# A change to a kernel

A Trainium2 kernel in raw Bass. Each change is traced through the code before it is run; then its result is given, and at the end why.

## The inputs

From the reference program:

~~~python
kernel_name = 'mk_audio_tower_d1_tok_audfeat512_r4_aff45f'
~~~

The reference program's inputs, by name, type and shape:

~~~text
x: float32 [32, 256, 64]
L0_tok_W: float32 [128, 320]
L0_tok_b: float32 [128]
L0_tok_gamma: float32 [128]
L0_tok_beta: float32 [128]
L0_attn_qkv_w: float32 [128, 384]
L0_attn_qkv_b: float32 [384]
L0_attn_rpb: float32 [16, 25]
L0_attn_proj_w: float32 [128, 128]
L0_attn_proj_b: float32 [128]
L0_ffn_Wg: float32 [128, 8]
L0_ffn_bg: float32 [8]
L0_ffn_W1: float32 [8, 128, 512]
L0_ffn_b1: float32 [8, 512]
L0_ffn_W2: float32 [8, 512, 128]
L0_ffn_b2: float32 [8, 128]
~~~

## The kernel

This version passes the check below. Parts that the changes do not touch are left out, as marked.

~~~python
import concourse.bass as bass
from concourse import mybir
from concourse.alu_op_type import AluOpType as ALU
from contextlib import ExitStack
F32 = mybir.dt.float32
F16 = mybir.dt.float16
I32 = mybir.dt.int32
ACT = mybir.ActivationFunctionType
AX = mybir.AxisListType
B, S, D = 32, 256, 64
TAPS = 5
L = S - TAPS + 1
C = 128
# ... lines 14 to 17 left out
NE, FF = 8, 512
FC = FF // C
# ... lines 20 to 22 left out
CT = CB * L
NC = B // CB
TT = 126
TPC = CT // TT
NT = NC * TPC
SUB = 63
NG = CT // SUB
# ... lines 30 to 35 left out
TOP = 2
BLK = 384
SPT = BLK // 128
NB = (TOP * NTOK + NE * (BLK - 1)) // BLK
REGION = NTOK + BLK
# ... lines 41 to 44 left out
XSCALE = 64.0
WSCALE = 64.0
# ... lines 47 to 53 left out
ALONE = NC - 4
GATED = [(c, c + 1) for c in range(0, ALONE, 2)] + [(c,) for c in range(ALONE, NC)]
# ... lines 56 to 61 stand in the diff
TILE_BUF = [c % 4 if c < 8 else c % 2 for c in range(NC)]
UNDER_PV = KS
POOL_ADDS = {c: (0, 1) for c in range(NC)} | {NC - 2: (0,), NC - 1: ()}
# ... lines 65 to 79 stand in the diff
        row *= n
    return bass.AP(tensor=t[:].tensor, offset=offset + part0 * row, ap=[[row, parts], *[list(d) for d in dims]])
def tower(nc, x, tok_W, tok_b, tok_gamma, tok_beta, qkv_w, qkv_b, rpb, proj_w, proj_b,
          Wg, bg, W1, b1, W2, b2, out):
    ctx = ExitStack()
    with ctx:
        def sb(name, shape, dt=F32):
            return ctx.enter_context(nc.sbuf_tensor(name, shape, dt))
        def sem(name):
            return ctx.enter_context(nc.semaphore(name))
        ident = sb("ident", [128, 128])
# ... lines 91 to 102 left out
        wg_sb = sb("wg_sb", [C, NE])
# ... lines 104 to 111 left out
        before = sb("before", [TT, TT], F16)
        ones16 = sb("ones16", [TT, TT], F16)
# ... lines 114 to 150 left out
        gxT = sb("gxT", [C, CT])
# ... lines 152 to 161 left out
        xrow = [[sb(f"xrow{j}_{i}", [TT, TPC, ROW]) for i in range(3)] +
                [view(pool_mem, TT, 4 * FF + j * TPC * ROW, [ROW, TPC], [1, ROW])] for j in range(TOP)]
        lg = sb("lg", [TT, GTILES, NE])
# ... lines 165 to 173 left out
        counted = sb("counted", [TT, NGR + 1, NE], F16)
        fresh = sb("fresh", [TT, NE], F16)
        weight = sb("weight", [TT, TOP, NT])
        tb_id = sb("tb_id", [SEGS, NB])
        tb_upto = sb("tb_upto", [SEGS, SEGS])
        tb_expert = sb("tb_expert", [1, SEGS])
        tb_m = sb("tb_m", [SEGS, 2])
# ... lines 181 to 198 stand in the diff
        halves1 = view(qk[1], C, 0, [1, NW // 2]).bitcast(F16)
        w1_hi, w1_lo, w2_hi, w2_lo = (h.rearrange("c (e f) -> c e f", e=NE) for h in (
            halves0[:, 0:NW], halves0[:, NW:2 * NW], halves0[:, 2 * NW:3 * NW], halves1))
        xb = [view(pool_mem, 128, i * SPT * ROW, [ROW, SPT], [1, ROW]) for i in range(4)]
        xh, xl = ([view(t, C, i * BLK // 2, [1, BLK // 2]).bitcast(F16) for i in range(2)] for t in (q_copy, xnT[0]))
        FB = FC * BLK
        act32 = [view(chan, C, i * FB, [1, FB]) for i in range(2)]
        act_hi = [view(chan, C, 2 * FB + i * FB, [1, FB // 2]).bitcast(F16) for i in range(2)]
        act_lo = [view(chan, C, 2 * FB + i * FB + FB // 2, [1, FB // 2]).bitcast(F16) for i in range(2)]
# ... lines 208 to 213 left out
        banks = ctx.enter_context(nc.psum_tensor("banks", [128, 8 * 512], F32))
        bank = [banks[:, 512 * i:512 * i + 512] for i in range(8)]
# ... lines 216 to 251 left out
        s_v = sem("s_v")
# ... lines 253 to 256 left out
        s_sc = sem("s_sc")
# ... lines 258 to 262 left out
        s_pv = sem("s_pv")
# ... lines 264 to 266 left out
        s_res = sem("s_res")
# ... lines 268 to 280 left out
        s_gxT = sem("s_gxT")
        s_lg = sem("s_lg")
        s_lgb = sem("s_lgb")
        s_rank = sem("s_rank")
        s_slot = sem("s_slot")
        s_scat = [sem(f"s_scat{i}") for i in range(4)]
# ... lines 287 to 293 stand in the diff
        s_wld = [sem(f"s_wld{i}") for i in range(WBUF)]
# ... lines 295 to 298 left out
        s_whalves = sem("s_whalves")
        s_xb = [sem(f"s_xb{i}") for i in range(4)]
        s_row = [sem(f"s_row{i}") for i in range(2)]
        s_xbT = sem("s_xbT")
        s_xh = sem("s_xh")
        s_xl = sem("s_xl")
        s_ids = sem("s_ids")
        s_h = sem("s_h")
        s_gelu = sem("s_gelu")
        s_hi32 = sem("s_hi32")
        s_act_hi = sem("s_act_hi")
        s_split = sem("s_split")
        s_y = sem("s_y")
        s_ev = sem("s_ev")
# ... lines 313 to 320 left out
        def wait(eng, semaphore, value):
            if isinstance(value, int) and value <= 0:
                return
            eng.wait_ge(semaphore, value)
# ... lines 325 to 334 left out
        def wait_alone(eng, semaphore, value):
            wait(eng, semaphore, value)
            if not isinstance(value, int):
                eng.sem_inc(s_passed, 1)
# ... lines 339 to 363 left out
        def chan_cols(c):
            return chan[:, bass.ds(c * CT, CT)]
        x_flat = x.rearrange("b s d -> (b s) d")
# ... lines 367 to 377 stand in the diff
        ADDS = len(STEPS)
        SUMS = (0, 1, 8, 9, 12)
        SMS = 5
# ... lines 381 to 384 left out
        def _(sp):
# ... lines 386 to 443 left out
            sp.dma_start(halves0[:, :].rearrange("c (h n) -> c h n", h=3),
                         w_halves[0:3].rearrange("h c e f -> c h (e f)")).then_inc(s_whalves, 16)
            sp.dma_start(halves1[:, :], w_halves[3].rearrange("c e f -> c (e f)")).then_inc(s_whalves, 16)
            sp.wait_ge(s_gconst, N_GCONST)
# ... lines 448 to 469 stand in the diff
                                 ).then_inc(s_xb[n % 4], 16)
            def fetch(c):
                u, n = c % 4, min(NEEDED[c], NB)
# ... lines 473 to 499 left out
        def _(pool):
# ... lines 501 to 590 left out
            def attention(c, par, inside):
# ... lines 592 to 595 left out
                if inside(-3) and c - 3 < ALONE:
# ... lines 597 to 603 stand in the diff
# ... lines 604 to 621 left out
        def _(pe):
# ... lines 623 to 720 left out
            def spread(c, between):
# ... lines 722 to 740 left out
                pe.wait_ge(s_sc, SMS * c + SMS)
                for g in range(NG):
                    if g > 1:
# ... lines 744 to 778 stand in the diff
                nc.tensor.matmul(t, ones16[:, :], counted[:, i, :], start=True, stop=False)
                for a in range(TPC):
                    ins = nc.tensor.matmul(t, ones16[:, :], chosen[:, a, :], start=False, stop=(a == TPC - 1))
# ... lines 782 to 792 stand in the diff
                        pe.wait_ge(s_add_dve, added_by_dve(c, b))
                    for t in range(2 * b, 2 * b + 2):
                        dst = bank[6][0:TT, C * t:C * t + C]
                        for j in SUMS:
                            nc.tensor.matmul(dst, pv[:, CT * j + TT * t:CT * j + TT * t + TT], proj_sb[:, :],
# ... lines 798 to 827 stand in the diff
                    nc.tensor.matmul(r[:, t:n, :], ones16[:, :], chosen[:, 0:n - t, :], start=False, stop=False)
# ... lines 829 to 844 stand in the diff
                    spread(c, between)
                else:
                    for g in range(NG):
# ... lines 848 to 857 stand in the diff
# ... lines 858 to 879 left out
# ... lines 880 to 929 stand in the diff
                    inner(b, u % 2, held["inner"])
                if inside(-1):
# ... lines 932 to 942 stand in the diff
            act.wait_ge(s_wT, 1)
            nc.scalar.activation(w_tap[:, 0:2, :].rearrange("p a o -> p (a o)"), bank[7][:, 0:256], ACT.Copy,
                                 scale=WSCALE)
# ... lines 946 to 1018 left out
            def deviations_again(g):
# ... lines 1020 to 1022 left out
                nc.scalar.activation(grstd[g % 2][:, :], gln[:, :], ACT.Exp, scale=-0.5).then_inc(s_grstd, 1)
            def token_rows(g):
# ... lines 1025 to 1030 stand in the diff
                    if j == 0:
# ... lines 1032 to 1035 left out
                ins.then_inc(s_rows, 1)
# ... lines 1037 to 1043 stand in the diff
                nc.scalar.copy(xnT[n % 2][:, :], bank[0][:, 0:CT]).then_inc(s_xnT, 1)
# ... lines 1045 to 1064 left out
            def keep_values(n):
# ... lines 1066 to 1071 stand in the diff
                nc.scalar.activation(pr[:, 0:n, :], lg[:, 0:n, :], ACT.Exp).then_inc(s_gexp, 1)
            def attention(c, par, inside):
# ... lines 1074 to 1078 left out
                if inside(3) and c + 3 > 1:
# ... lines 1080 to 1086 stand in the diff
                if c - 1 in ENDS_WITH:
# ... lines 1088 to 1146 left out
            over_chunks(attention)
# ... lines 1148 to 1158 stand in the diff
                    e = nc.scalar.value_load(tab_e[0:1, bass.ds(b, 1)], min_val=0, max_val=NE - 1)
                    wait(act, s_split, FC * (b - 1))
# ... lines 1161 to 1189 left out
        def _(dve):
# ... lines 1191 to 1215 left out
            for n in range(HALF):
                V.tensor_copy(bias[0:32, 0:HALF - n, n], rel_bias[0:32, KS + HALF:KS + 2 * HALF - n]
# ... lines 1218 to 1223 stand in the diff
            dve.wait_ge(s_bias_half, 2 * HALF + 2)
            V.tensor_tensor(bias_lo[:, :, :], bias[:, :, :], bias_hi[:, :, :], ALU.subtract).then_inc(s_bias_half, 1)
# ... lines 1226 to 1337 left out
                return view(t, TT, 0, [1, n], [0, NE])
# ... lines 1339 to 1345 stand in the diff
                dve.wait_ge(s_lgb, GATED[i][-1] + 1)
                V.tensor_reduce(gm[:, 0:n], lg[:, 0:n, :], AX.X, ALU.max).then_inc(s_g, 1)
# ... lines 1348 to 1374 left out
            def second_pick(group, i):
# ... lines 1376 to 1386 left out
                elif i == 4:
                    ins = V.tensor_tensor(h, ranks_of(n), per_tile(gm, n), ALU.is_equal)
                elif i == 5:
                    ins = V.tensor_tensor(chosen[:, 0:n, :], hot[:, 0, 0:n, :], h, ALU.add)
                else:
                    ins = V.tensor_tensor(weight[:, 1, t0:t0 + n], gs[:, 0:n], weight[:, 0, t0:t0 + n], ALU.mult)
                ins.then_inc(s_g, 1)
            def slot_step(group, i):
                n = tiles_of(group)
# ... lines 1396 to 1402 stand in the diff
                    V.tensor_tensor(hit[:, :, 0:n, :].rearrange("p j t e -> p j (t e)"),
                                    hot[:, :, 0:n, :].rearrange("p j t e -> p j (t e)"),
                                    view(slot, TT, 0, [0, TOP], [1, n * NE]), ALU.mult).then_inc(s_slot, 1)
# ... lines 1406 to 1416 left out
                elif i == 5:
# ... lines 1418 to 1420 left out
                    V.tensor_copy(idx[group % 4][:, :, 0:n], pos[:, :, 0:n]).then_inc(s_slot, 1)
            n = [0]
            def step(ins):
# ... lines 1424 to 1483 stand in the diff
                        dve.wait_ge(s_lnst, NC)
                        variances(1, rest)
                    if c == 0 and g == 6:
# ... lines 1487 to 1507 stand in the diff
                if inside(-1):
# ... lines 1509 to 1513 left out
                if gated is not None:
                    gate_sum(gated)
                    gate_reciprocal(gated)
# ... lines 1517 to 1526 stand in the diff
# ... lines 1527 to 1539 left out
                if gated is not None and c != NC - 1:
                    for i in range(7):
# ... lines 1542 to 1547 stand in the diff
# ... lines 1548 to 1567 left out
            def result_rows(b, buf):
                if b >= 4:
# ... lines 1570 to 1579 stand in the diff
                                None, ALU.mult).then_inc(s_hi32, 1)
# ... lines 1581 to 1595 left out
            def experts(b, u, inside):
# ... lines 1597 to 1601 left out
                if inside(0):
                    result_rows(b, u % 4)
                    for (c, j), at in ADDED_AT.items():
                        if at == b:
                            add_result(c, j)
# ... lines 1607 to 1613 stand in the diff
                    upper(b, u % 2, 3)
# ... lines 1615 to 1627 stand in the diff
                first, second = (comb[c % 4][:, j, :].rearrange("p (t c) -> p t c", t=TPC) for j in range(TOP))
                rows = tile_rows(tokens, c)
                done = LATE[0] + 2 * i
# ... lines 1631 to 1656 left out
~~~

## The check

Each version is built for the chip and then run in the instruction-level simulator with its race detector on. The run must end, and the outputs must be finite and agree with the reference within bounds. A version can fail by a data race, a semaphore race, a deadlock, NaN or inf, wrong values, a read of memory that it has not written, or a refusal by the build. The simulator fills memory that was never written with NaN and refuses most reads of bytes that still belong to an earlier tile. The race detector takes semaphore waits and drains, with what follows from them, as order. Queue order serves between TensorE's matmuls and transposes, except in the row-tile case below; on another engine it does not order a compute instruction's write after an earlier compute instruction's read, whatever the distance. It also counts as data races, when nothing orders them, two engines on one PSUM bank and 32-partition quadrant, reads included; two matmuls from different row tiles of one tiling mode into one bank and quadrant; and two Pool instructions in which different Q7 cores both read or both write the same 16 partitions, the cores being counted from each operand's start partition. A wait on an engine's compute instruction covers its earlier compute instructions. Most reads of SBUF or PSUM bytes last written under another tensor's name are refused, padding included.

## Change 1, to the kernel above

~~~diff
--- before.py
+++ after.py
@@ -56,6 +56,9 @@
 GATE_OF = {c: i for i, cs in enumerate(GATED) for c in cs}
 ENDS_WITH = {cs[-1]: i for i, cs in enumerate(GATED)}
 GTILES = 2 * TPC
+GT_BANK = [5 if g == NC - 1 else 0 for g in range(NC)]
+LG_BANK = [5 if g >= NC - 2 else 0 for g in range(NC)]
+RANK_BANK = [{NC - 2: 7, NC - 1: 6}.get(cs[0], 3) for cs in GATED]
 Q_BANK = {n: 5 if n == 1 else 1 for n in range(NC)}
 V_BANK = {n: 4 if n < 2 else 1 for n in range(NC)}
 TILE_BANK = [4 + c % 4 if c < 8 else 6 + c % 2 for c in range(NC)]
@@ -65,15 +68,16 @@
 NGR = len(GATED)
 SEGS = NGR * NE
 EARLY = 8
-KNOWN = GATE_OF[NC - 3] + 1
-LEVELS = (NC - 5, NC - 4, NC - 3)
-NEEDED = [(TOP * CT * (GATED[GATE_OF[c]][-1] + 1) + NE * (BLK - 1)) // BLK for c in range(NC)]
+KNOWN = GATE_OF[ALONE - 1] + 1
+SENT_KNOWN, SENT_ALL = 1, 2
+NEEDED = [max((TOP * CT * (GATED[GATE_OF[c]][-1] + 1) + NE * (BLK - 1)) // BLK, EARLY + NE) for c in range(NC)]
 FETCH_AT = [n + 6 + c % 2 for c, n in enumerate(NEEDED)]
 STORE_AT = [FETCH_AT[c] + 5 + c % 2 for c in range(NC)]
 LATE = [c for c in range(NC) if STORE_AT[c] > NB + 2]
 SCALED_AT = {(c, j): FETCH_AT[c] - 1 + c % 2 + j for c in range(NC) if c not in LATE for j in range(TOP)}
 ADDED_AT = {cj: at + 1 for cj, at in SCALED_AT.items()}
 ROUND_UP = 2.0 ** 23
+ROUND_SIGNED = 1.5 * 2.0 ** 23
 def view(t, parts, offset, *dims, part0=0):
     row = 1
     for n in t.shape[1:]:
@@ -181,18 +185,18 @@
         tb_new = sb("tb_new", [SEGS, 1])
         tb_end = sb("tb_end", [SEGS, 1])
         tb_start = sb("tb_start", [SEGS, 1])
-        tb_vals = sb("tb_vals", [SEGS, 6])
-        tb_counts = sb("tb_counts", [TT, len(LEVELS), KNOWN * NE], F16)
-        tb_full = sb("tb_full", [SEGS, len(LEVELS)])
-        tb_late = sb("tb_late", [1, len(LEVELS), EARLY])
-        tb_need = sb("tb_need", [1, EARLY])
+        tb_vals = sb("tb_vals", [SEGS, 3])
+        tb_each = sb("tb_each", [KNOWN * NE, NE])
+        tb_same = sb("tb_same", [KNOWN * NE, SEGS])
+        tb_taken = sb("tb_taken", [KNOWN * NE, 1])
+        tb_gone = sb("tb_gone", [SEGS, 1])
         tb_has = sb("tb_has", [SEGS, NB])
         tb_e = sb("tb_e", [1, NB])
         tb_u = sb("tb_u", [1, NB])
         tab_e = sb("tab_e", [1, NB], I32)
-        tab_row = sb("tab_row", [1, NB, 2], I32)
+        tab_row = sb("tab_row", [1, NB], I32)
         gelu_table = sb("gelu_table", [1, 1])
-        first_row = [sb(f"first_row{i}", [1, 2], I32) for i in range(2)]
+        first_row = [sb(f"first_row{i}", [1, 1], I32) for i in range(2)]
         tab_pad = sb("tab_pad", [1, NE], I32)
         NW = NE * FF
         halves0 = view(qk[0], C, 0, [1, 3 * NW // 2]).bitcast(F16)
@@ -287,7 +291,7 @@
         s_total = sem("s_total")
         s_table = sem("s_table")
         s_tab_pad = sem("s_tab_pad")
-        s_tb_counts = sem("s_tb_counts")
+        s_same = sem("s_same")
         s_level = sem("s_level")
         s_pads = sem("s_pads")
         s_pad_last = sem("s_pad_last")
@@ -367,11 +371,14 @@
         out_flat = out.rearrange("b t c -> (b t) c")
         N_PAR = 5
         N_GCONST = 25
-        EARLY_NEW, EARLY_HAS, TABLE_EARLY = 8, 14, 22
-        REST_NEW, REST_HAS, TABLE = 5, 10, 22 + 15
-        RANKS = 320
+        EARLY_NEW, EARLY_HAS, TABLE_EARLY = 5, 10, 16
+        REST_NEW, REST_HAS, TABLE = 6, 12, 16 + 17
+        EARLY_AT, EARLY_ROWS = 448, 456
+        RANKS = 448
         GS = 15
         SLS = 6
+        def X_BANK(b):
+            return 2 if b == 0 else 4
         ROUTES = 16 * TOP * TPC
         ACT_HI = (1, 2)
         STEPS = ((0, 4, 4), (8, 10, 2), (0, 2, 2))
@@ -448,22 +455,19 @@
             sp.dma_start(slots[NE * REGION:NE * REGION + BLK, :].rearrange("(k p) c -> p k c", p=128), pad[:, :, :]
                          ).then_inc(s_pad_last, 16)
             sp.wait_ge(s_table, TABLE_EARLY)
+            sp.wait_ge(s_level, SENT_KNOWN)
             def load_block(b, u, inside):
                 if inside(3):
                     n = b + 3
                     if n == EARLY:
                         sp.wait_ge(s_table, TABLE)
-                    width = 2 if n < EARLY else 1
-                    sp.dma_start(first_row[n % 2][:, 0:width], tab_row[0:1, n, 0:width]).then_inc(s_row[n % 2], 16)
+                    sp.dma_start(first_row[n % 2][:, :], tab_row[0:1, n:n + 1]).then_inc(s_row[n % 2], 16)
                 if inside(2):
                     n = b + 2
                     sp.wait_ge(s_row[n % 2], 16 * (n // 2) + 16)
                     row = nc.sync.value_load(first_row[n % 2][0:1, 0:1], min_val=0, max_val=NE * REGION)
-                    if n < EARLY:
-                        level = nc.sync.value_load(first_row[n % 2][0:1, 1:2], min_val=1, max_val=len(LEVELS) + 1)
-                        wait_alone(sp, s_level, level)
-                    elif n == EARLY:
-                        sp.wait_ge(s_level, len(LEVELS) + 1)
+                    if n == EARLY:
+                        sp.wait_ge(s_level, SENT_ALL)
                     wait(sp, s_xbT, n - 3)
                     wait(sp, s_ids, n - 3)
                     sp.dma_start(xb[n % 4][:, :, :], slots[bass.ds(row, BLK), :].rearrange("(k p) c -> p k c", p=128)
@@ -597,7 +601,7 @@
                     send(c - 3)
                 if inside(-2) and c - 2 >= ALONE:
                     send(c - 2)
-                    if c - 3 in LEVELS:
+                    if c - 3 == ALONE - 1:
                         landed(c - 3)
             for i in range(NC):
                 split_weight(i)
@@ -744,35 +748,49 @@
                         upper_half(g)
                     half(g, p_lo, False).then_inc(s_px, 1)
                     between(g)
-            def table_counts(groups):
-                n = NE * groups
-                pe.wait_ge(s_slot, SLS * groups)
-                if groups == KNOWN:
-                    pe.wait_ge(s_tb_counts, 1)
-                else:
-                    pe.wait_ge(s_table, TABLE_EARLY)
-                    pe.wait_ge(s_tab_pad, 1)
+            def early_counts():
+                n = NE * KNOWN
+                pe.wait_ge(s_slot, SLS * KNOWN)
+                pe.wait_ge(s_v, NC)
                 for col, upto in enumerate((1, 0)):
-                    nc.tensor.matmul(bank[7][0:n, col:col + 1],
-                                     counted[:, upto:upto + groups, :].rearrange("p i e -> p (i e)"), ones16[:, 0:1],
+                    nc.tensor.matmul(bank[1][0:n, EARLY_AT + col:EARLY_AT + col + 1],
+                                     counted[:, upto:upto + KNOWN, :].rearrange("p i e -> p (i e)"), ones16[:, 0:1],
                                      start=True, stop=True)
-                if groups == KNOWN:
-                    for i in range(len(LEVELS)):
-                        nc.tensor.matmul(bank[7][0:n, 4 + i:5 + i], tb_counts[:, i, :], ones16[:, 0:1], start=True, stop=True)
-                nc.tensor.matmul(bank[7][0:n, 2:3], tb_expert[:, 0:n], ident[0:1, 0:1], start=True, stop=True
+                nc.tensor.matmul(bank[1][0:n, EARLY_AT + 2:EARLY_AT + 3], tb_expert[:, 0:n], ident[0:1, 0:1],
+                                 start=True, stop=True).then_inc(s_total, 1)
+            def early_ends():
+                n = NE * KNOWN
+                pe.wait_ge(s_table, EARLY_NEW)
+                nc.tensor.matmul(bank[1][0:n, EARLY_AT + 3:EARLY_AT + 4], tb_upto[0:n, 0:n], tb_new[0:n, :],
+                                 start=True, stop=True).then_inc(s_total, 1)
+            def early_rows():
+                n = NE * KNOWN
+                pe.wait_ge(s_table, EARLY_HAS)
+                for j in range(2):
+                    ins = nc.tensor.matmul(bank[1][0:1, EARLY_ROWS + EARLY * j:EARLY_ROWS + EARLY * j + EARLY],
+                                           tb_vals[0:n, j:j + 1], tb_has[0:n, 0:EARLY], start=True, stop=True)
+                ins.then_inc(s_total, 1)
+            def rest_counts():
+                pe.wait_ge(s_slot, SLS * NGR)
+                pe.wait_ge(s_table, TABLE_EARLY)
+                pe.wait_ge(s_same, 2)
+                pe.wait_ge(s_tab_pad, 1)
+                for col, upto in enumerate((1, 0)):
+                    nc.tensor.matmul(bank[7][0:SEGS, col:col + 1],
+                                     counted[:, upto:upto + NGR, :].rearrange("p i e -> p (i e)"), ones16[:, 0:1],
+                                     start=True, stop=True)
+                nc.tensor.matmul(bank[7][0:SEGS, 4:5], tb_same[:, :], tb_taken[:, :], start=True, stop=True)
+                nc.tensor.matmul(bank[7][0:SEGS, 2:3], tb_expert[:, :], ident[0:1, 0:1], start=True, stop=True
                                  ).then_inc(s_total, 1)
-            def table_ends(groups, done):
-                n = NE * groups
-                pe.wait_ge(s_table, done)
-                nc.tensor.matmul(bank[7][0:n, 3:4], tb_upto[0:n, 0:n], tb_new[0:n, :], start=True, stop=True
+            def rest_ends():
+                pe.wait_ge(s_table, TABLE_EARLY + REST_NEW)
+                nc.tensor.matmul(bank[7][0:SEGS, 3:4], tb_upto[:, :], tb_new[:, :], start=True, stop=True
                                  ).then_inc(s_total, 1)
-            def table_rows(groups, done):
-                n = NE * groups
-                lo, hi = (0, EARLY) if groups == KNOWN else (EARLY, NB)
-                pe.wait_ge(s_table, done)
-                for j in range(6 if groups == KNOWN else 3):
-                    ins = nc.tensor.matmul(bank[7][0:1, 64 * (j + 1) + lo:64 * (j + 1) + hi], tb_vals[0:n, j:j + 1],
-                                           tb_has[0:n, lo:hi], start=True, stop=True)
+            def rest_rows():
+                pe.wait_ge(s_table, TABLE_EARLY + REST_HAS)
+                for j in range(3):
+                    ins = nc.tensor.matmul(bank[7][0:1, 64 * (j + 1) + EARLY:64 * (j + 1) + NB], tb_vals[:, j:j + 1],
+                                           tb_has[:, EARLY:NB], start=True, stop=True)
                 ins.then_inc(s_total, 1)
             def totals(i):
                 t = bank[7][0:TT, NE:2 * NE]
@@ -782,11 +800,7 @@
                 ins.then_inc(s_total, 1)
             def project(c):
                 pe.wait_ge(s_pv, NG * c + NG)
-                if c == NC - 1:
-                    table_counts(KNOWN)
                 for b in range(CB):
-                    if c == NC - 1 and b == 1:
-                        table_ends(KNOWN, EARLY_NEW)
                     if b in POOL_ADDS[c]:
                         pe.wait_ge(s_add, added_by_pool(c, b))
                     else:
@@ -798,30 +812,35 @@
                                              start=(j == SUMS[0]), stop=False)
                         ins = nc.tensor.matmul(dst, add_rows[:, :], tokens[:, c * TPC + t, :], start=False, stop=True)
                     ins.then_inc(s_proj, 1)
-                if c == NC - 1:
-                    table_rows(KNOWN, EARLY_HAS)
             def gate_transposes(g, tiles):
                 if tiles[0] == 0:
                     pe.wait_ge(s_xrow, g + 1)
                     pe.wait_ge(s_xnT, min(g + 5, NC))
                     wait(pe, s_lgb, g)
                 for t in tiles:
-                    ins = nc.tensor.transpose(bank[0][:, TT * t:TT * t + TT], xrow[0][g % 4][:, t, 0:C],
+                    ins = nc.tensor.transpose(bank[GT_BANK[g]][:, TT * t:TT * t + TT], xrow[0][g % 4][:, t, 0:C],
                                               ident[0:TT, 0:TT])
                 if tiles[-1] == TPC - 1:
                     ins.then_inc(s_gT, 1)
             def gate_logits(g):
                 pe.wait_ge(s_gxT, g + 1)
+                wait(pe, s_lgb, g)
+                if g == NC - 2:
+                    pe.wait_ge(s_pv, NG * NC)
                 for t in range(TPC):
-                    ins = nc.tensor.matmul(bank[0][0:TT, NE * t:NE * t + NE], gxT[:, TT * t:TT * t + TT], wg_sb[:, :],
+                    ins = nc.tensor.matmul(bank[LG_BANK[g]][0:TT, NE * t:NE * t + NE], gxT[:, TT * t:TT * t + TT], wg_sb[:, :],
                                            start=True, stop=True)
                 ins.then_inc(s_lg, 1)
             def ranks(i, first):
                 n = tiles_of(i)
-                r = bank[3][0:TT, RANKS:RANKS + n * NE].rearrange("p (t e) -> p t e", t=n)
+                r = bank[RANK_BANK[i]][0:TT, RANKS:RANKS + n * NE].rearrange("p (t e) -> p t e", t=n)
                 if first:
                     pe.wait_ge(s_g, GS * i + GS - 1)
                     wait(pe, s_slot, SLS * i)
+                    if RANK_BANK[i] == 7:
+                        pe.wait_ge(s_pv, NG * NC)
+                    elif RANK_BANK[i] == 6:
+                        pe.wait_ge(s_res, NC)
                     pe.wait_ge(s_sc, SMS * min(GATED[i][-1] + 3, NC))
                     nc.tensor.matmul(r, before[:, :], chosen[:, 0:n, :], start=True, stop=False)
                 for t in range(1, n // 2) if first else range(n // 2, n):
@@ -829,16 +848,60 @@
                 if not first:
                     nc.tensor.matmul(r, ones16[:, :], view(counted, TT, NE * i, [0, n], [1, NE]), start=False, stop=True
                                      ).then_inc(s_rank, 1)
+            def block_transposes(b, buf):
+                pe.wait_ge(s_xb[buf], 4 * (b - buf) + 16)
+                wait(pe, s_xl, b)
+                if b == 0:
+                    pe.wait_ge(s_sc, SMS * NC)
+                for t in range(SPT):
+                    ins = nc.tensor.transpose(bank[X_BANK(b)][:, 128 * t:128 * t + 128], xb[buf][:, t, 0:C], ident[:, :])
+                ins.then_inc(s_xbT, 1)
+            def inner(b, par, e):
+                pe.wait_ge(s_xl, b + 1)
+                for i in range(FC):
+                    if b == 0 and i == FC - 1:
+                        pe.wait_ge(s_slot, SLS * (NGR - 3) + 1)
+                    wait(pe, s_gelu, FC * (b - 1) + i + 1)
+                    of_expert = (slice(None), bass.ds(e, 1), slice(C * i, C * i + C))
+                    hi, lo = (w[of_expert].rearrange("p a c -> p (a c)") for w in (w1_hi, w1_lo))
+                    dst = bank[i][:, 0:BLK]
+                    nc.tensor.matmul(dst, hi, xh[par][:, :], start=True, stop=False)
+                    nc.tensor.matmul(dst, hi, xl[par][:, :], start=False, stop=False)
+                    nc.tensor.matmul(dst, lo, xh[par][:, :], start=False, stop=True
+                                     ).then_inc(s_h, 1)
+            def outer(b, par, e):
+                pe.wait_ge(s_split, FC * b + FC)
+                wait(pe, s_ev, b - 1)
+                for t in range(SPT):
+                    for i in range(FC):
+                        of_expert = (slice(None), bass.ds(e, 1), slice(C * i, C * i + C))
+                        hi, lo = (w[of_expert].rearrange("p a c -> p (a c)") for w in (w2_hi, w2_lo))
+                        a = BLK * i + 128 * t
+                        dst = bank[5 + par][:, 128 * t:128 * t + 128]
+                        nc.tensor.matmul(dst, act_hi[par][:, a:a + 128], hi,
+                                         start=(i == 0), stop=False)
+                        nc.tensor.matmul(dst, act_hi[par][:, a:a + 128], lo,
+                                         start=False, stop=False)
+                        ins = nc.tensor.matmul(dst, act_lo[par][:, a:a + 128], hi,
+                                               start=False, stop=(i == FC - 1))
+                ins.then_inc(s_y, 1)
+            def expert_of(b):
+                return nc.tensor.value_load(tab_e[0:1, bass.ds(b, 1)], min_val=0, max_val=NE - 1)
+            held = {}
             def attention(c, par, inside):
                 def between(g):
                     if g == 1 and inside(2):
                         queries(c + 2)
                     if g < TPC and inside(3) and c + 3 > 1:
                         transposes(c + 3, (g,))
+                    if g == 2 and c - 2 == NC - 1:
+                        block_transposes(1, 1)
                     if g in (2, 3) and c - 2 in ENDS_WITH:
                         ranks(ENDS_WITH[c - 2], g == 2)
                     if g == 3 and c - 2 == NC - 1:
                         totals(NGR - 1)
+                    if g == 4 and c == NC - 1:
+                        block_transposes(0, 0)
                     if g > 4 and inside(-1):
                         gate_transposes(c - 1, ((0,), (1,), (2, 3))[g - 5])
                 if inside(0):
@@ -848,10 +911,21 @@
                         between(g)
                 if inside(1):
                     scores(c + 1)
+                if c == NC - 2:
+                    early_counts()
                 if inside(-1):
                     gate_logits(c - 1)
+                if c == NC - 2:
+                    early_ends()
+                if c == NC - 1:
+                    pe.wait_ge(s_whalves, 32)
+                    pe.wait_ge(s_table, TABLE_EARLY)
+                    held["inner"] = expert_of(0)
+                    inner(0, 0, held["inner"])
                 if inside(0):
                     project(c)
+                if c == NC - 2:
+                    early_rows()
                 if inside(3) and c + 3 > 0:
                     keys(c + 3)
                 if inside(2):
@@ -880,50 +954,10 @@
             for c in range(13, NC):
                 tiles(c)
             over_chunks(attention)
-            pe.wait_ge(s_whalves, 32)
-            pe.wait_ge(s_table, TABLE_EARLY)
-            def block_transposes(b, buf):
-                pe.wait_ge(s_xb[buf], 4 * (b - buf) + 16)
-                wait(pe, s_xl, b)
-                for t in range(SPT):
-                    ins = nc.tensor.transpose(bank[4][:, 128 * t:128 * t + 128], xb[buf][:, t, 0:C], ident[:, :])
-                ins.then_inc(s_xbT, 1)
-            def inner(b, par, e):
-                pe.wait_ge(s_xl, b + 1)
-                for i in range(FC):
-                    if b == 0 and i == FC - 1:
-                        pe.wait_ge(s_slot, SLS * (NGR - 1) + 1)
-                    wait(pe, s_gelu, FC * (b - 1) + i + 1)
-                    of_expert = (slice(None), bass.ds(e, 1), slice(C * i, C * i + C))
-                    hi, lo = (w[of_expert].rearrange("p a c -> p (a c)") for w in (w1_hi, w1_lo))
-                    dst = bank[i][:, 0:BLK]
-                    nc.tensor.matmul(dst, hi, xh[par][:, :], start=True, stop=False)
-                    nc.tensor.matmul(dst, hi, xl[par][:, :], start=False, stop=False)
-                    nc.tensor.matmul(dst, lo, xh[par][:, :], start=False, stop=True
-                                     ).then_inc(s_h, 1)
-            def outer(b, par, e):
-                pe.wait_ge(s_split, FC * b + FC)
-                wait(pe, s_ev, b - 1)
-                for t in range(SPT):
-                    for i in range(FC):
-                        of_expert = (slice(None), bass.ds(e, 1), slice(C * i, C * i + C))
-                        hi, lo = (w[of_expert].rearrange("p a c -> p (a c)") for w in (w2_hi, w2_lo))
-                        a = BLK * i + 128 * t
-                        dst = bank[5 + par][:, 128 * t:128 * t + 128]
-                        nc.tensor.matmul(dst, act_hi[par][:, a:a + 128], hi,
-                                         start=(i == 0), stop=False)
-                        nc.tensor.matmul(dst, act_hi[par][:, a:a + 128], lo,
-                                         start=False, stop=False)
-                        ins = nc.tensor.matmul(dst, act_lo[par][:, a:a + 128], hi,
-                                               start=False, stop=(i == FC - 1))
-                ins.then_inc(s_y, 1)
-            def expert_of(b):
-                return nc.tensor.value_load(tab_e[0:1, bass.ds(b, 1)], min_val=0, max_val=NE - 1)
-            held = {}
             def experts(b, u, inside):
-                if inside(1):
+                if inside(1) and 1 < b + 1:
                     block_transposes(b + 1, (u + 1) % 4)
-                if inside(0):
+                if inside(0) and b > 0:
                     if b == EARLY:
                         pe.wait_ge(s_table, TABLE)
                     held["inner"] = expert_of(b)
@@ -932,11 +966,11 @@
                     outer(b - 1, (u - 1) % 2, held["outer"])
                 held["outer"] = held.get("inner")
                 if b == 0:
-                    table_counts(NGR)
+                    rest_counts()
                 elif b == 1:
-                    table_ends(NGR, TABLE_EARLY + REST_NEW)
+                    rest_ends()
                 elif b == 2:
-                    table_rows(NGR, TABLE_EARLY + REST_HAS)
+                    rest_rows()
             over_blocks(nc.tensor, experts)
         @block.scalar
         def _(act):
@@ -1025,6 +1059,8 @@
                 act.wait_ge(s_gnmr, g + 1)
                 earlier_sent(act, g)
                 for j in range(TOP):
+                    if j == 1 and g == NC - 1:
+                        rows_transposed(g)
                     for t in range(TPC):
                         ins = nc.scalar.activation(xrow[j][g % 4][:, t, 0:C], tokens[0:TT, g * TPC + t, :], ACT.Identity,
                                                    bias=gnmr[g % 2][:, t:t + 1], scale=grstd[g % 2][:, t:t + 1])
@@ -1037,7 +1073,7 @@
             def rows_transposed(g):
                 act.wait_ge(s_gT, g + 1)
                 wait(act, s_lg, g)
-                nc.scalar.copy(gxT[:, :], bank[0][:, 0:CT]).then_inc(s_gxT, 1)
+                nc.scalar.copy(gxT[:, :], bank[GT_BANK[g]][:, 0:CT]).then_inc(s_gxT, 1)
             def keep_transposed(n):
                 act.wait_ge(s_xnTp, n + 1)
                 wait(act, s_vp, n - 1)
@@ -1066,6 +1102,11 @@
                 act.wait_ge(s_vp, n + 1)
                 wait(act, s_pv, NG * (n - 1))
                 padded(v[n % 2], V_BANK[n], qkv_b_c[:, 2:3]).then_inc(s_v, 1)
+            def upper_input(b):
+                act.wait_ge(s_xbT, b + 1)
+                wait(act, s_h, FC * (b - 1))
+                nc.scalar.activation(xh[b % 2][:, :], bank[X_BANK(b)][:, 0:BLK], ACT.Copy, scale=XSCALE
+                                     ).then_inc(s_xh, 1)
             def gate_exponentials(i):
                 n = tiles_of(i)
                 act.wait_ge(s_g, GS * i + 2)
@@ -1080,7 +1121,9 @@
                     keep_transposed(c + 3)
                 if inside(4) and c + 4 > 1:
                     normalise(c + 4)
-                if inside(-1):
+                if c == NC - 1:
+                    upper_input(0)
+                if inside(-1) and c - 1 < NC - 1:
                     rows_transposed(c - 1)
                 if inside(1):
                     exponentials(c + 1)
@@ -1148,11 +1191,8 @@
             nc.scalar.activation(gelu_table[:, :], ident[0:1, 0:1], ACT.Gelu_apprx_tanh)
             act.wait_ge(s_table, TABLE_EARLY)
             def experts(b, u, inside):
-                if inside(1):
-                    act.wait_ge(s_xbT, b + 2)
-                    wait(act, s_h, FC * b)
-                    nc.scalar.activation(xh[(u + 1) % 2][:, :], bank[4][:, 0:BLK], ACT.Copy, scale=XSCALE
-                                         ).then_inc(s_xh, 1)
+                if inside(1) and 1 < b + 1:
+                    upper_input(b + 1)
                 if inside(0):
                     if b == EARLY:
                         act.wait_ge(s_table, TABLE)
@@ -1218,6 +1258,11 @@
                               ).then_inc(s_bias_half, 1)
                 V.tensor_copy(bias[32:64, KS - HALF + n:KS, SUB - 1 - n], rel_bias[32:64, n:HALF]
                               ).then_inc(s_bias_half, 1)
+            V.tensor_reduce(tb_each[:, :], view(ident, KNOWN * NE, 0, [1, NE], [NE, KNOWN]), AX.X, ALU.add
+                            ).then_inc(s_same, 1)
+            dve.wait_ge(s_same, 1)
+            V.tensor_copy(tb_same[:, :].rearrange("p (i e) -> p i e", e=NE), view(tb_each, KNOWN * NE, 0, [0, NGR], [1, NE])
+                          ).then_inc(s_same, 1)
             dve.wait_ge(s_bias_half, 2 * HALF)
             V.tensor_copy(bias_hi[:, :, :], bias[:, :, :]).then_inc(s_bias_half, 1)
             V.tensor_copy(ident16[:, :], ident[:, :]).then_inc(s_bias_half, 1)
@@ -1339,7 +1384,8 @@
             def gate_bias(g):
                 at = TPC * (g - GATED[GATE_OF[g]][0])
                 dve.wait_ge(s_lg, g + 1)
-                V.tensor_tensor(lg[:, at:at + TPC, :], bank[0][0:TT, 0:TPC * NE].rearrange("p (t e) -> p t e", t=TPC),
+                V.tensor_tensor(lg[:, at:at + TPC, :],
+                                bank[LG_BANK[g]][0:TT, 0:TPC * NE].rearrange("p (t e) -> p t e", t=TPC),
                                 view(bg_sb, TT, 0, [0, TPC], [1, NE]), ALU.add).then_inc(s_lgb, 1)
             def gate_less_max(i):
                 n = tiles_of(i)
@@ -1396,7 +1442,7 @@
                 if i == 0:
                     dve.wait_ge(s_rank, group + 1)
                     V.tensor_tensor(slot[:, 0:n, :],
-                                    bank[3][0:TT, RANKS:RANKS + n * NE].rearrange("p (t e) -> p t e", t=n),
+                                    bank[RANK_BANK[group]][0:TT, RANKS:RANKS + n * NE].rearrange("p (t e) -> p t e", t=n),
                                     view(region, TT, 0, [0, n], [1, NE]), ALU.add).then_inc(s_slot, 1)
                 elif i == 1:
                     dve.wait_ge(s_slot, SLS * group + 1)
@@ -1424,60 +1470,77 @@
                 n[0] += 1
                 ins.then_inc(s_table, 1)
                 dve.wait_ge(s_table, n[0])
-            def table_new(groups, total):
-                r = slice(0, NE * groups)
-                dve.wait_ge(s_total, total)
-                step(V.tensor_scalar(tb_m[r, :], bank[7][r, 0:2], 1.0 / BLK, (BLK / 2 - 0.25) / BLK, ALU.mult, ALU.add))
-                step(V.tensor_scalar(tb_m[r, :], tb_m[r, :], ROUND_UP, None, ALU.add))
-                step(V.tensor_scalar(tb_m[r, :], tb_m[r, :], ROUND_UP, None, ALU.subtract))
-                step(V.tensor_copy(tb_vals[r, 0:1], bank[7][r, 2:3]))
-                if groups == KNOWN:
-                    step(V.tensor_scalar(tb_full[r, :], bank[7][r, 4:4 + len(LEVELS)], 1.0 / BLK,
-                                         -(BLK / 2 - 0.25) / BLK, ALU.mult, ALU.add))
-                    step(V.tensor_scalar(tb_full[r, :], tb_full[r, :], ROUND_UP, None, ALU.add))
-                    step(V.tensor_scalar(tb_vals[r, 3:6], tb_full[r, :], ROUND_UP, None, ALU.subtract))
+            def early_new():
+                r = slice(0, NE * KNOWN)
+                dve.wait_ge(s_total, 1)
+                step(V.tensor_scalar(tb_m[r, :], bank[1][r, EARLY_AT:EARLY_AT + 2], 1.0 / BLK,
+                                     -(BLK / 2 - 0.25) / BLK, ALU.mult, ALU.add))
+                step(V.tensor_scalar(tb_m[r, :], tb_m[r, :], ROUND_SIGNED, None, ALU.add))
+                step(V.tensor_scalar(tb_m[r, :], tb_m[r, :], ROUND_SIGNED, None, ALU.subtract))
+                step(V.tensor_copy(tb_vals[r, 0:1], bank[1][r, EARLY_AT + 2:EARLY_AT + 3]))
                 step(V.tensor_tensor(tb_new[r, :], tb_m[r, 0:1], tb_m[r, 1:2], ALU.subtract))
-            def table_has(groups, total):
-                r = slice(0, NE * groups)
-                lo, hi = (0, EARLY) if groups == KNOWN else (EARLY, NB)
-                dve.wait_ge(s_total, total)
-                step(V.tensor_copy(tb_end[r, :], bank[7][r, 3:4]))
+            def early_has():
+                r = slice(0, NE * KNOWN)
+                dve.wait_ge(s_total, 2)
+                step(V.tensor_copy(tb_end[r, :], bank[1][r, EARLY_AT + 3:EARLY_AT + 4]))
                 step(V.tensor_tensor(tb_start[r, :], tb_end[r, :], tb_new[r, :], ALU.subtract))
                 step(V.tensor_tensor(tb_vals[r, 1:2], tb_m[r, 1:2], tb_start[r, :], ALU.subtract))
-                if groups == KNOWN:
-                    step(V.memset(tb_vals[:, 2:3], 1.0))
-                step(V.tensor_scalar(tb_has[r, lo:hi], tb_id[r, lo:hi], tb_start[r, 0:1], None, ALU.is_ge))
-                step(V.scalar_tensor_tensor(tb_has[r, lo:hi], tb_id[r, lo:hi], tb_end[r, 0:1], tb_has[r, lo:hi],
+                step(V.tensor_scalar(tb_has[r, 0:EARLY], tb_id[r, 0:EARLY], tb_start[r, 0:1], None, ALU.is_ge))
+                step(V.scalar_tensor_tensor(tb_has[r, 0:EARLY], tb_id[r, 0:EARLY], tb_end[r, 0:1], tb_has[r, 0:EARLY],
                                             ALU.is_lt, ALU.mult))
-            def table_blocks(groups, total):
-                lo, hi = (0, EARLY) if groups == KNOWN else (EARLY, NB)
-                dve.wait_ge(s_total, total)
-                experts_of, first_of, live = (bank[7][0:1, 64 * j + lo:64 * j + hi] for j in (1, 2, 3))
-                e, u = tb_e[0:1, lo:hi], tb_u[0:1, lo:hi]
-                step(V.tensor_scalar(tab_e[:, lo:hi], experts_of, float(NE), float(NE - 1), ALU.add, ALU.min))
+            def early_taken():
+                step(V.tensor_scalar(tb_taken[:, :], tb_start[0:NE * KNOWN, :], -1.0, float(EARLY), ALU.mult, ALU.add))
+                step(V.tensor_scalar(tb_taken[:, :], tb_taken[:, :], 0.0, tb_new[0:NE * KNOWN, 0:1], ALU.max, ALU.min))
+            def early_blocks():
+                dve.wait_ge(s_total, 3)
+                experts_of, first_of = (bank[1][0:1, EARLY_ROWS + EARLY * j:EARLY_ROWS + EARLY * j + EARLY] for j in range(2))
+                e, u = tb_e[0:1, 0:EARLY], tb_u[0:1, 0:EARLY]
+                step(V.tensor_scalar(tab_e[:, 0:EARLY], experts_of, float(NE), float(NE - 1), ALU.add, ALU.min))
                 step(V.tensor_scalar(e, experts_of, float(NE), float(REGION), ALU.add, ALU.mult))
-                step(V.tensor_tensor(u, live, tb_id[0:1, lo:hi], ALU.mult))
+                step(V.tensor_tensor(u, first_of, tb_id[0:1, 0:EARLY], ALU.add))
+                step(V.scalar_tensor_tensor(tab_row[:, 0:EARLY], u, float(BLK), e, ALU.mult, ALU.add))
+            def rest_new():
+                dve.wait_ge(s_total, 5)
+                step(V.tensor_copy(tb_gone[:, :], bank[7][0:SEGS, 4:5]))
+                step(V.tensor_scalar(tb_m[:, :], bank[7][0:SEGS, 0:2], 1.0 / BLK, (BLK / 2 - 0.25) / BLK, ALU.mult, ALU.add))
+                step(V.tensor_scalar(tb_m[:, :], tb_m[:, :], ROUND_UP, None, ALU.add))
+                step(V.tensor_scalar(tb_m[:, :], tb_m[:, :], ROUND_UP, tb_gone[:, 0:1], ALU.subtract, ALU.max))
+                step(V.tensor_copy(tb_vals[:, 0:1], bank[7][0:SEGS, 2:3]))
+                step(V.tensor_tensor(tb_new[:, :], tb_m[:, 0:1], tb_m[:, 1:2], ALU.subtract))
+            def rest_has():
+                at = slice(EARLY, NB)
+                dve.wait_ge(s_total, 6)
+                step(V.tensor_scalar(tb_end[:, :], bank[7][0:SEGS, 3:4], float(EARLY), None, ALU.add))
+                step(V.tensor_tensor(tb_start[:, :], tb_end[:, :], tb_new[:, :], ALU.subtract))
+                step(V.tensor_tensor(tb_vals[:, 1:2], tb_m[:, 1:2], tb_start[:, :], ALU.subtract))
+                step(V.memset(tb_vals[:, 2:3], 1.0))
+                step(V.tensor_scalar(tb_has[:, at], tb_id[:, at], tb_start[:, 0:1], None, ALU.is_ge))
+                step(V.scalar_tensor_tensor(tb_has[:, at], tb_id[:, at], tb_end[:, 0:1], tb_has[:, at],
+                                            ALU.is_lt, ALU.mult))
+            def rest_blocks():
+                at = slice(EARLY, NB)
+                dve.wait_ge(s_total, 7)
+                experts_of, first_of, live = (bank[7][0:1, 64 * j + EARLY:64 * j + NB] for j in (1, 2, 3))
+                e, u = tb_e[0:1, at], tb_u[0:1, at]
+                step(V.tensor_scalar(tab_e[:, at], experts_of, float(NE), float(NE - 1), ALU.add, ALU.min))
+                step(V.tensor_scalar(e, experts_of, float(NE), float(REGION), ALU.add, ALU.mult))
+                step(V.tensor_tensor(u, live, tb_id[0:1, at], ALU.mult))
                 step(V.tensor_tensor(u, first_of, u, ALU.add))
-                if groups == KNOWN:
-                    step(V.tensor_tensor(tb_late[:, :, :], view(banks, 1, 512 * 7 + 64 * 4, [64, len(LEVELS)], [1, EARLY]),
-                                         view(tb_u, 1, 0, [0, len(LEVELS)], [1, EARLY]), ALU.is_le))
-                    step(V.tensor_reduce(tb_need[:, :], view(tb_late, 1, 0, [1, EARLY], [EARLY, len(LEVELS)]), AX.X,
-                                         ALU.add))
-                    step(V.tensor_scalar(view(tab_row, 1, 1, [2, EARLY]), tb_need[:, :], 1.0, None, ALU.add))
-                step(V.scalar_tensor_tensor(view(tab_row, 1, 2 * lo, [2, hi - lo]), u, float(BLK), e, ALU.mult, ALU.add))
-            def counts_by_segment():
-                dve.wait_ge(s_slot, SLS * KNOWN)
-                V.tensor_copy(tb_counts[:, :, :].rearrange("p l (i e) -> p l i e", e=NE),
-                              view(counted, TT, NE * (GATE_OF[LEVELS[0]] + 1), [NE, len(LEVELS)], [0, KNOWN], [1, NE])
-                              ).then_inc(s_tb_counts, 1)
+                step(V.scalar_tensor_tensor(tab_row[:, at], u, float(BLK), e, ALU.mult, ALU.add))
             def pad_rows():
                 dve.wait_ge(s_total, 4)
                 V.tensor_tensor(tab_pad[:, :], bank[7][0:1, NE:2 * NE], region[0:1, :], ALU.add).then_inc(s_tab_pad, 1)
+            def lower_input(b, par):
+                dve.wait_ge(s_xh, b + 1)
+                V.scalar_tensor_tensor(xl[par][:, :], bank[X_BANK(b)][:, 0:BLK], XSCALE, xh[par][:, :], ALU.mult,
+                                       ALU.subtract).then_inc(s_xl, 1)
             def attention(c, par, inside):
                 def slots_between(g):
                     if c - 2 in ENDS_WITH and 4 <= g:
                         for i in ((0,), (1,), (2, 3), (4, 5))[g - 4]:
                             slot_step(ENDS_WITH[c - 2], i)
+                    if c == NC - 1 and g == 6:
+                        lower_input(0, 0)
                     if c == 0 and g < 3:
                         tile_stats(13 + g)
                     if c == 0 and g == 3:
@@ -1487,21 +1550,19 @@
                         shifts_of_rest(rest)
                 if inside(0):
                     weigh(c, par, slots_between)
-                    if c == NC - 1:
-                        counts_by_segment()
                     add_up(c)
                 elif c - 2 in ENDS_WITH:
                     for i in range(6):
                         slot_step(ENDS_WITH[c - 2], i)
-                    if c == NC:
-                        table_blocks(KNOWN, 3)
-                        assert n[0] == TABLE_EARLY
-                    elif c == NC + 1:
+                    if c == NC + 1:
                         pad_rows()
                 if inside(2):
                     products(c + 2, par, 0)
                 if inside(1):
                     softmax_less_max(c + 1)
+                if c == NC - 2:
+                    early_new()
+                    assert n[0] == EARLY_NEW
                 if inside(2):
                     products(c + 2, par, 1)
                 gated = ENDS_WITH.get(c - 1)
@@ -1517,10 +1578,8 @@
                     first_pick(gated, 0)
                 if inside(1):
                     softmax_scale(c + 1)
-                if c == NC - 1:
-                    table_new(KNOWN, 1)
-                    assert n[0] == EARLY_NEW
-                    table_has(KNOWN, 2)
+                if c == NC - 2:
+                    early_has()
                     assert n[0] == EARLY_HAS
                 if gated is not None and c == NC - 1:
                     for i in range(1, 4):
@@ -1542,6 +1601,10 @@
                         second_pick(gated, i)
                 if inside(0) and c < NC - 1:
                     residual_shift(c)
+                if c == NC - 2:
+                    early_taken()
+                    early_blocks()
+                    assert n[0] == TABLE_EARLY
             dve.wait_ge(s_gconst, N_GCONST)
             products(0, 0, 0)
             products(0, 0, 1)
@@ -1570,10 +1633,6 @@
                     dve.wait_ge(s_ysc[buf], sent(b - 4))
                 V.tensor_copy(ids[buf][:, :], xb[buf][:, :, C:C + 1].bitcast(I32).rearrange("p k a -> p (k a)")
                               ).then_inc(s_ids, 1)
-            def lower_input(b, par):
-                dve.wait_ge(s_xh, b + 1)
-                V.scalar_tensor_tensor(xl[par][:, :], bank[4][:, 0:BLK], XSCALE, xh[par][:, :], ALU.mult,
-                                       ALU.subtract).then_inc(s_xl, 1)
             def upper(b, par, i):
                 dve.wait_ge(s_gelu, FC * b + i + 1)
                 V.tensor_scalar(act_hi[par][:, BLK * i:BLK * i + BLK], act32[par][:, BLK * i:BLK * i + BLK], HSCALE,
@@ -1607,7 +1666,7 @@
                     wait(dve, s_y, b - 1)
                     upper(b, u % 2, 0)
                     lower(b, u % 2, 0)
-                if inside(1):
+                if inside(1) and 1 < b + 1:
                     lower_input(b + 1, (u + 1) % 2)
                 if inside(0):
                     lower(b, u % 2, 1)
@@ -1615,13 +1674,13 @@
                     lower(b, u % 2, 2)
                     lower(b, u % 2, 3)
                 if b == 0:
-                    table_new(NGR, 5)
+                    rest_new()
                     assert n[0] == TABLE_EARLY + REST_NEW
                 elif b == 1:
-                    table_has(NGR, 6)
+                    rest_has()
                     assert n[0] == TABLE_EARLY + REST_HAS
                 elif b == 2:
-                    table_blocks(NGR, 7)
+                    rest_blocks()
                     assert n[0] == TABLE
             over_blocks(V, experts)
             for i, c in enumerate(LATE):
~~~

### Trace

1. Hunks in order.
   - Constants: GT_BANK, LG_BANK and RANK_BANK added; KNOWN and NEEDED changed; SENT_KNOWN and SENT_ALL added in place of LEVELS; ROUND_SIGNED added.
   - SBUF: tb_vals narrowed; tb_each, tb_same, tb_taken and tb_gone added; tb_counts, tb_full, tb_late and tb_need removed; tab_row and first_row become one wide.
   - Semaphores: s_tb_counts becomes s_same.
   - Table constants, RANKS 320 to 448, X_BANK (block 0 in bank 2, others in bank 4).
   - SP: one s_level wait in front, another at block 8.
   - Pool: in `attention`, landed only after chunk ALONE-1.
   - PE: early table in bank 1 at c=NC-2; rest table in bank 7; gate and rank banks moved; block_transposes(0), inner(0) and block_transposes(1) pulled into attention.
   - ACT: rows_transposed(NC-1) inside token_rows; upper_input(0) at c=NC-1; the experts call is guarded.
   - DVE: tb_each and tb_same; new table functions; lower_input(0,0) in weigh; the experts call is guarded.

2. Sizes. SUB=63, TT=126, L=252; the gate tiles `((0,), (1,), (2, 3))` give TPC=4, so CT=504, CB=2, NC=16, NG=8. ALONE=12; GATED has six pairs and four singles, so NGR=10, SEGS=80, KNOWN=6 and KNOWN*NE=48. NB=(16128+3064)//384=49. Rank columns end at 448+64=512, inside the bank. Removed tb_counts was 384 bytes per partition; tb_same is 320 and tb_each 32, so space does not grow meaningfully.

3. s_table counts. early_new has 5 steps, early_has 5 (10), early_taken 2 plus early_blocks 4 (16 = TABLE_EARLY). rest_new has 6, rest_has 6 (12), rest_blocks 5 (17). All match. s_total: early counts, ends and rows 1, 2, 3 at c=14; totals 4 at c=17; rest 5, 6, 7. These match the DVE waits.

4. Table arithmetic. Early: count/384 - 0.49935, rounded at 1.5*2^23, is a floor: 384k gives k-0.49935 and rounds to k; 384k+383 gives k+0.498 and rounds to k; 0 gives zero. Chunks 0..11 have 12096 picks, at least 23 full blocks, so ids 0..7 are all covered and no live flag is needed. tb_taken is EARLY-start clipped to [0, new]; tb_same sums it per expert. Rest takes max(ceil, gone) on both sides and offsets the ends by EARLY. The numbers agree.

5. Does bank 1 collide with the early table? `pe.wait_ge(s_v, NC)` puts the last value evacuation before it. DVE reads columns 448..450 before step 5, and early_ends waits EARLY_NEW; early_rows waits EARLY_HAS; inner(0) waits TABLE_EARLY, after the DVE reads in early_blocks. No overlap.

6. inner(0) at c=15 writes banks 0..3, columns 0:384. Bank 0: gate_logits(14), just before it, waits s_gxT 15, so ACT's copy of bank 0 is done; later gate work uses bank 5. Bank 2: block 0's transposes wait `s_sc, SMS * NC`, and inner waits s_xl 1, after ACT and DVE have read them. Bank 3: `SLS * (NGR - 3) + 1` is 43, the rank read of group 7 (chunk 13), the last one in bank 3. Groups 8 and 9 use banks 7 and 6. Closed.

7. Banks 5, 6 and 7 late. gate_logits(14) waits s_pv 128 before bank 5. gate_transposes(15) waits s_lgb 15 and gate_logits(15) waits s_gxT 16. ranks(9) waits s_slot 54, so totals in bank 7 follow the reading of group 8's ranks. outer(0) in bank 5 waits s_split. No collision in the printed lines.

8. Early block 0: can c=15 stall? PE block_transposes(0) at g=4 waits SP's load. SP needs s_table 16 (end of DVE c=14) and s_level 1 (Pool c=14, landed(11)); neither needs c=15. SP's waits before the weight load are left out. ACT then runs upper_input(0), and DVE runs lower_input(0,0) at g=6. rows_transposed(15) in token_rows waits s_gT 16. PE's gate_transposes(15) waits s_xrow 16; the increment of s_xrow is left out, though the `if j == 0:` after the tiles suits it. That chain can proceed.

9. Now block 1. Is each stage issued for it exactly once?
   - PE: block_transposes(1, 1) at c=17, g=2. In experts, `if inside(1) and 1 < b + 1` at b=0 is 1 < 1, false, so it is not repeated. Correct; blocks 2 and up follow from b=1.
   - ACT: attention calls `upper_input(0)` only, at c == NC - 1. In experts, `if inside(1) and 1 < b + 1: upper_input(b + 1)` at b=-1 is 1 < 0, false; at b=0, false; at b=1 it is upper_input(2). upper_input is a new function, so unprinted unchanged lines cannot call it. upper_input(1) is never issued.
   - DVE: attention calls `lower_input(0, 0)` only; the experts call has the same guard, so its first call there is lower_input(2, ...). lower_input(1, 1) does not appear.

10. Consequence in semaphore values. After attention, s_xbT=2, s_xh=1, s_xl=1.
    - ACT at b=0 issues gelu on inner(0)'s banks; DVE at b=0 splits them. Block 0 proceeds.
    - PE at b=1 begins with block_transposes(2, 2), which does `wait(pe, s_xl, b)` with b=2. s_xl is 1.
    - DVE at b=1 reaches lower_input(2, 0), which waits s_xh >= 3. s_xh is 1 and can rise only through upper_input.
    - ACT at b=1 issues upper_input(2), which waits s_xbT >= 3. That third increment comes from PE's block_transposes(2), which is stuck.
    The three waits form a cycle: PE on s_xl, DVE on s_xh, ACT on s_xbT. Even if ACT passed, s_xh would reach 2, short of DVE's 3.

11. Could another engine break it? Only upper_input increments s_xh in the printed code, and only lower_input increments s_xl. SP and Pool touch neither. The Trainium skill's hang page names an unsatisfiable set of semaphore waits as a cause of a hang; this is one, on every schedule.

12. Remaining places. tb_each reads ident ahead of the s_bias_half wait; that wait counts DVE's own 2*HALF copies, so the order on ident must come from the left-out lines above. xh[0] in q_copy and xl[0] in xnT[0] are written after s_xbT 1, which lies behind s_sc 80 and PE's earlier projections. Neither place is a fault.

13. Weighing: bank moves, table counts and aliases hold in the printed lines. The guard `1 < b + 1` on ACT and DVE removes block 1's split while nothing else issues it; PE's inner(1) could never get its input, and the stall comes at b=1 before any block-1 result. The forecast is a deadlock.

Verdict before the run: it deadlocks (chance of passing: 3 in 100).

### Result

The version deadlocked.

~~~text
DeadlockException: Deadlock detected!
simulate(): machine quiescent with 23 timeline(s) still parked — deadlock:
  core 0 I-13313: parked on SemWait { wait: SyncWait { sync_type: semaphore, id: 196, ant_name: Some("s_xbT"), wait_mode: sem_ge_imm, wait_value: Some(3), wait_reg: None }, receive_overhead_ns: 4 }
  core 0 I-17495: parked on SemWait { wait: SyncWait { sync_type: semaphore, id: 201, ant_name: Some("s_gelu"), wait_mode: sem_ge_imm, wait_value: Some(5), wait_reg: None }, receive_overhead_ns: 7 }
  core 0 I-2147: parked on SemWait { wait: SyncWait { sync_type: semaphore, id: 206, ant_name: Some("s_ev"), wait_mode: sem_ge_imm, wait_value: Some(1), wait_reg: None }, receive_overhead_ns: 8 }
[cut]
~~~

## Trying a fix

Steps 9 and 10 found this. ACT parks in `upper_input(2)` on `s_xbT` 3. The `s_gelu` 5 wait matches DVE's `upper(1, ...)`, ahead of step 10's `lower_input(2, 0)`. Both `1 < b + 1` guards must issue block 1 and skip only block 0; PE's guard is right.

~~~diff
--- before.py
+++ after.py
@@ -1192,5 +1192,5 @@
             act.wait_ge(s_table, TABLE_EARLY)
             def experts(b, u, inside):
-                if inside(1) and 1 < b + 1:
+                if inside(1) and 0 < b + 1:
                     upper_input(b + 1)
                 if inside(0):
@@ -1667,5 +1667,5 @@
                     upper(b, u % 2, 0)
                     lower(b, u % 2, 0)
-                if inside(1) and 1 < b + 1:
+                if inside(1) and 0 < b + 1:
                     lower_input(b + 1, (u + 1) % 2)
                 if inside(0):
~~~

At b=0, ACT finds `s_xbT` 2 from chunk step 17 and raises `s_xh` to 2; DVE then raises `s_xl` to 2, so PE passes `block_transposes(2, 2)` and `inner(1)`. Block 0 is still issued once, in attention. No space or table count changes. The risk is a race or wrong value that the deadlock hid, such as bank 4's earlier use or an alias in the left-out lines. The printed waits look sound, so a pass is likely. Chance of passing: 83 in 100.

The patched version passed the check.

The run confirms that issuing block 1's split on ACT and DVE removes the deadlock and that no race or wrong value hidden behind it fails the check; the patched version was not run on a chip. The patch cures the fault and keeps all of the hoisting, block 1's early transposes on PE included. The only waits it adds are those inside the two calls for block 1. No run tested the two guards alone, so neither is proven by itself.

## Why change 1 failed

The deciding rule, from the code, is that a wait is met only by increments that are issued; the Trainium skill's page on debugging hangs lists unsatisfiable semaphore waits as a cause. Before the change, the expert loops held `block_transposes`, the lines that are now `upper_input` and the call of `lower_input`, each behind a plain `if inside(1):`, so each block was issued once on every engine. A chip would hang as well (not run).

The trace in hindsight. The forecast was right, by the right cause. Step 9 decided it, and step 10's wait of the scalar engine is borne out. Recounted, the s_table totals 5, 10, 16, 6, 12, 17, the sizes in step 2 and the wait value 43 hold. Step 10 is false about the vector engine: at b=1 it does not reach `lower_input(2, 0)`, because `upper(b, u % 2, 0)` comes before it and waits s_gelu >= 5, so the cycle runs through s_xbT, s_xl and s_gelu, not s_xh. The uncut messages show the waits on s_xbT and s_gelu; PE's wait on s_xl is read from the code. Steps 8 and 12 rested partly on left-out lines (the weight load's earlier waits, the increment of s_xrow, the order on ident). The patched version keeps those places as they are, so its pass closes them for the simulator only.

To carry over. When the first blocks of a pipelined loop are hoisted out, list for each engine which block numbers the hoisted code issues, and check that its own loop guard skips exactly those; here PE hoisted blocks 0 and 1, the scalar and vector engines only block 0.
